# A change to a kernel

A Trainium2 kernel in raw Bass. Each change is traced through the code before it is run; then its result is given, and at the end why.

## The inputs

From the reference program:

~~~python
kernel_name = 'mk_vit_tower_cls_d1_tok_img1024_r4_543267'
~~~

The reference program's inputs, by name, type and shape:

~~~text
x: float32 [32, 3, 96, 96]
cls_tok: float32 [1, 1, 256]
L0_tok_cls_token: float32 [1, 1, 256]
L0_tok_cls_pos_embedding: float32 [1, 1, 256]
L0_tok_ln1_g: float32 [768]
L0_tok_ln1_b: float32 [768]
L0_tok_W: float32 [768, 256]
L0_tok_bias: float32 [256]
L0_tok_ln2_g: float32 [256]
L0_tok_ln2_b: float32 [256]
L0_attn_W: float32 [768, 256]
L0_attn_b: float32 [768]
L0_ffn_centroids: float32 [8, 256]
L0_ffn_ln_g: float32 [8, 256]
L0_ffn_ln_b: float32 [8, 256]
L0_ffn_w1: float32 [8, 1024, 256]
L0_ffn_b1: float32 [8, 1024]
L0_ffn_w2: float32 [8, 256, 1024]
L0_ffn_b2: float32 [8, 256]
~~~

## The kernel

This version passes the check below. Parts that the changes do not touch are left out, as marked.

~~~python
from contextlib import ExitStack
import numpy as np
import concourse.bass as bass
from concourse import mybir
F32 = mybir.dt.float32
I32 = mybir.dt.int32
ALU = mybir.AluOpType
ACT = mybir.ActivationFunctionType
AX = mybir.AxisListType
IMAGES, CHANNELS, SIDE, PATCH = 32, 3, 96, 16
GRID = SIDE // PATCH
PATCHES = GRID * GRID
PATCH_DIM = CHANNELS * PATCH * PATCH
D = 256
HEADS, HEAD_DIM = 16, 16
EXPERTS, HIDDEN = 8, 1024
EPS = 1e-5
TEMPERATURE = 10000.0
P = 128
T = PATCHES + 2
PER_TILE = 3
TT = PER_TILE * T
TP = PER_TILE * PATCHES
TILES = -(-IMAGES // PER_TILE)
LAST_IMAGES = IMAGES - (TILES - 1) * PER_TILE
TOKENS = IMAGES * T
KX = PATCH_DIM // P
KD = D // P
KF = HIDDEN // P
HC = P // HEAD_DIM
GROUPS = -(-HEADS // PER_TILE)
VW = HEAD_DIM + 1
MASKED = -1e30
SLOT_TILES = (TOKENS - EXPERTS) // P + EXPERTS
ROW = 2 * D + 8
NO_TOKEN = 4096.0
RING = 3
_WIDTHS = [("ident", P), ("before", P), ("iota", P), ("head_of_row", HC), ("head_in_stack", HEADS),
# ... lines 39 to 41 left out
COLS = {}
# ... lines 43 to 46 left out
TABLE = _at
def attention_tower(nc, x, tok_add, tok_add2, tok_gain, ln1_g, ln1_b, tok_w, tok_bias, wqk, wv, bqk, bv,
                    centroids, expert_cols, expert_b2, w1, w2, table, out):
    rows_dram = nc.dram_tensor("token_rows", (TOKENS, ROW), F32)
    with ExitStack() as ctx:
        def sb(name, shape, dt=F32):
            return ctx.enter_context(nc.sbuf_tensor(name, shape, dt))
        def sem(name):
            return ctx.enter_context(nc.semaphore(name))
        tab = sb("tab", [P, TABLE])
        ones = sb("ones", [P, P])
        w1_sb = sb("w1_sb", [P, EXPERTS, KD, HIDDEN])
        w2_sb = sb("w2_sb", [P, EXPERTS, KF, D])
        b2_sb = sb("b2_sb", [P, EXPERTS, D])
# ... lines 61 to 64 left out
        def sa(name, shape, dt=F32):
            return phase_a.enter_context(nc.sbuf_tensor(name, shape, dt))
# ... lines 67 to 112 left out
        tot = sb("tot", [P, EXPERTS, TILES])
        r_cmp = sb("r_cmp", [P, EXPERTS, TOKENS // P + 1])
        n_tiles = sb("n_tiles", [P, EXPERTS])
        tile_end = sb("tile_end", [P, EXPERTS])
# ... lines 117 to 123 left out
        row_hot = sb("row_hot", [P, TILES, P])
        slot = sb("slot", [P, SLOT_TILES])
        slot_m1 = sb("slot_m1", [P, SLOT_TILES])
        empty = sb("empty", [P, SLOT_TILES])
        gather_all = sb("gather_all", [P, SLOT_TILES], I32)
        scatter_all = sb("scatter_all", [P, SLOT_TILES], I32)
        e_cmp = sb("e_cmp", [P, SLOT_TILES, EXPERTS])
        e_sum = sb("e_sum", [P, SLOT_TILES])
        expert = sb("expert", [P, SLOT_TILES], I32)
        gather_idx = sb("gather_idx", [P, RING], I32)
        scatter_idx = sb("scatter_idx", [P, RING], I32)
        cur = sb("cur", [P, RING, 2 * KD + KF])
        rows = sb("rows", [P, RING, ROW])
        zT = sb("zT", [P, KD, P])
        hid = sb("hid", [P, HIDDEN])
        hidT = sb("hidT", [P, KF, P])
        y1 = sb("y1", [P, D])
        yout = sb("yout", [P, RING, D])
        ps = ctx.enter_context(nc.psum_tensor("ps", [P, 8, 512], F32))
        def c(name, n=P):
            a, w = COLS[name]
            return tab[0:n, a:a + w]
        ident = c("ident")
        def bank(n, width, parts=P, banks=1):
            return ps[0:parts, n:n + banks, :].rearrange("p b n -> p (b n)")[:, 0:width]
        p_xT = ps[:, 0:2, 0:3 * TP]
        p_v = bank(0, PER_TILE * D, TT, 2)
        p_z = bank(2, D, TT)
        p_hT = bank(3, KD * TT)
        p_aff = ps[0:TT, 2, 256:256 + EXPERTS]
        p_qk = bank(4, 4 * TT)
        p_o = bank(5, HEADS * VW, TT)
        p_s = ps[0:TT, 6:8, 0:HC * T]
        p_pT = [ps[0:TT, 6, 0:4 * TT], ps[0:TT, 7, 0:2 * TT]]
        p_count = bank(2, 2 * EXPERTS * TILES)
        p_slot = bank(4, SLOT_TILES)
        p_zT = bank(0, KD * P)
        p_up = bank(1, HIDDEN, P, 2)
        p_hidT = bank(5, KF * P, P, 2)
        p_down = bank(7, D)
        s_consts = sem("consts_loaded")
        s_w = sem("experts_loaded")
        s_set = sem("buffers_set")
        s_wfold = sem("tok_weights_scaled")
        s_lnb = sem("ln1_shift_spread")
        s_crow_ps = sem("tok_row_summed")
        s_crow = sem("tok_row_ready")
        s_shift = sem("shift_ready")
# ... lines 172 to 217 left out
        s_aff = sem("affinity_kept")
        s_amax = sem("affinity_max")
        s_aexp = sem("alpha_exp")
        s_ainc = sem("alpha_plus_one")
        s_alpha = sem("alpha_ready")
        s_stored = [sem("rows_stored_even"), sem("rows_stored_odd")]
        s_var = [sem(f"variance_eps_{n}") for n in range(5)]
        s_rstd = [sem(f"rstd_{n}") for n in range(5)]
        s_passed_dve = sem("waits_passed_vector")
        s_passed_pool = sem("waits_passed_pool")
        SETS = 5 + 3 + PER_TILE
        CONSTS = 16 * 15
        LN_X, LN_Z, LN_H, LN_H1, LN_XN = range(5)
        def in_loop(t):
            return not isinstance(t, int)
        def above_zero(count):
            return in_loop(count) or count > 0
        def lacks(t, ahead):
            return not in_loop(t) and not 0 <= t + ahead < TILES
        def last(t):
            return not in_loop(t) and t == TILES - 1
        PAIRS = (1, (TILES - 3) // 2)
        SLOT_RINGS = (1, (SLOT_TILES - RING) // RING)
        r_dve = sem("routing_step")
        s_hot = sem("onehot_ready")
        s_count = sem("counts_summed")
        s_rowhot = sem("slot_hots_ready")
        s_slotp = sem("slots_summed")
        s_route = sem("routing_ready")
        s_idx = sem("index_columns_ready")
        s_gather = [sem(f"rows_gathered_{n}") for n in range(RING)]
        s_scatter = [sem(f"rows_scattered_{n}") for n in range(RING)]
        s_cur = sem("expert_columns_ready")
        s_zTp = sem("zn_transposed")
        s_zTe = sem("zT_ready")
        s_up = sem("up_summed")
        s_hid = sem("hidden_kept")
        s_hidTp = sem("hidden_transposed")
        s_relu = sem("hidden_relu")
        s_down = sem("down_summed")
        s_y1 = sem("y_plus_b2")
        s_y = sem("y_ready")
        block = ctx.enter_context(nc.Block())
        @block.sync
        def _(sp):
            def load_x(j, b):
                t = 2 * j + b
                if above_zero(t - 1):
                    sp.wait_ge(s_xTp, t - 1)
                n = LAST_IMAGES * PATCHES if last(t) else TP
                sp.dma_start(xin[0:n, b, :], x[bass.ds(t * TP, n), :]).then_inc(s_x[b], 16)
            def load_expert(e):
                sp.dma_start(w1_sb[:, bass.ds(e, 1), :, :].rearrange("p e c n -> p (e c n)"),
                             w1[bass.ds(e * P, P), :]).then_inc(s_w, 16)
                sp.dma_start(w2_sb[:, bass.ds(e, 1), :, :].rearrange("p e c n -> p (e c n)"),
                             w2[bass.ds(e * P, P), :]).then_inc(s_w, 16)
            def store_rows(j, b):
                t = 2 * j + b
                sp.wait_ge(s_row, t + 1)
                sp.wait_ge(s_base, t + 1)
                sp.wait_ge(s_alpha, t + 1)
                n = LAST_IMAGES * T if last(t) else TT
                sp.dma_start(rows_dram[bass.ds(t * TT, n), :], rowbuf[0:n, b, :]).then_inc(s_stored[b], 16)
            def step(j, b):
                t = 2 * j + b
                if not lacks(t, 2):
                    load_x(j + 1, b)
                if in_loop(t) or t < EXPERTS:
                    load_expert(t)
                if not lacks(t, -1):
                    store_rows(j - 1 + b, 1 - b)
# ... lines 289 to 299 left out
        def _(pool):
            def inv_std(n, moments, t, parts=TT):
                pool.wait_ge(moments, t + 1)
                nc.gpsimd.tensor_tensor(var_eps[0:parts, n:n + 1], mv[0:parts, n, 1:2], eps_col[0:parts, :],
                                        ALU.add).then_inc(s_var[n], 1)
                pool.wait_ge(s_var[n], t + 1)
                nc.gpsimd.tensor_tensor(rstd[0:parts, n:n + 1], var_eps[0:parts, n:n + 1], half_col[0:parts, :],
                                        ALU.pow).then_inc(s_rstd[n], 1)
            def key_blocks(t):
                pool.wait_ge(s_k, t + 1)
                if above_zero(t):
                    pool.wait_ge(s_sp, t)
                for ch in range(KD):
                    for i in range(PER_TILE):
                        ins = nc.gpsimd.tensor_tensor(
                            kblk[:, ch, i, :, :],
                            kT[:, ch, i * T:(i + 1) * T].unsqueeze(1).to_broadcast([P, HC, T]),
                            c("head_of_row").unsqueeze(2).to_broadcast([P, HC, T]), ALU.mult)
                ins.then_inc(s_kblk, 1)
            def base(j, b):
                t = 2 * j + b
                pool.wait_ge(s_x2, t + 1)
                if above_zero(16 * j):
                    pool.wait_ge(s_stored[b], 16 * j)
                nc.gpsimd.tensor_tensor(rowbuf[:, b, D:2 * D], h1[:, :], xn[:, :], ALU.add).then_inc(s_base, 1)
            def value_bias(t, b):
                pool.wait_ge(s_h, t + 1)
                if above_zero(t - 1):
                    pool.wait_ge(s_h1, t - 1)
                nc.gpsimd.tensor_tensor(hb[:, b, :], h[:, :], bv_sb[:, :], ALU.add).then_inc(s_hb, 1)
            nc.gpsimd.memset(eps_col[:], EPS).then_inc(s_set, 1)
            nc.gpsimd.memset(half_col[:], -0.5).then_inc(s_set, 1)
            nc.gpsimd.memset(xT[:], 0.0).then_inc(s_set, 1)
            nc.gpsimd.memset(qT[:], 0.0).then_inc(s_set, 1)
            nc.gpsimd.memset(probT[:], 0.0).then_inc(s_set, 1)
            pool.wait_ge(s_set, SETS)
            pool.wait_ge(s_consts, CONSTS)
            inv_std(LN_X, s_xmv, 0, TP)
            inv_std(LN_Z, s_zmv, 0)
# ... lines 339 to 357 left out
            step(0, 1)
            with pool.Fori(*PAIRS) as j:
                step(j, 0)
                step(j, 1)
            for t in range(TILES - 3, TILES):
                step(t // 2, t % 2)
            inv_std(LN_H1, s_h1mv, TILES - 1)
            inv_std(LN_XN, s_x2mv, TILES - 1)
            base((TILES - 1) // 2, (TILES - 1) % 2)
            pool.wait_ge(s_stored[0], 16 * -(-TILES // 2))
            pool.wait_ge(s_stored[1], 16 * (TILES // 2))
            def gather(j, u):
                t = RING * j + u
                pool.wait_ge(s_idx, t + 1)
                if above_zero(t - RING + 1):
                    pool.wait_ge(s_y, t - RING + 1)
                pool.sem_inc(s_passed_pool, 1)
                nc.gpsimd.indirect_dma_start(
                    rows[:, u, :], None, rows_dram[:, :],
                    bass.IndirectOffsetOnAxis(ap=gather_idx[:, u:u + 1], axis=0)).then_inc(s_gather[u], 16)
            def scatter(j, u):
                t = RING * j + u
                pool.wait_ge(s_y, t + 1)
                pool.sem_inc(s_passed_pool, 1)
                nc.gpsimd.indirect_dma_start(
                    out, bass.IndirectOffsetOnAxis(ap=scatter_idx[:, u:u + 1], axis=0), yout[:, u, :], None,
                    bounds_check=TOKENS - 1, oob_is_err=False).then_inc(s_scatter[u], 16)
            def slot_step(j, u):
                scatter(j, u)
                t = RING * j + u
                if in_loop(t) or t + RING < SLOT_TILES:
                    gather(j + 1, u)
            for u in range(RING):
                gather(0, u)
            for u in range(RING):
                slot_step(0, u)
            with pool.Fori(*SLOT_RINGS) as j:
                for u in range(RING):
                    slot_step(j, u)
            for t in range(SLOT_RINGS[1] * RING, SLOT_TILES):
                slot_step(t // RING, t % RING)
            for u in range(RING):
                pool.wait_ge(s_scatter[u], 16 * len(range(u, SLOT_TILES, RING)))
        @block.scalar
        def _(act):
            small = [(tab[:, :], table), (ln1[:, 0, :], ln1_g), (ln1[:, 1, :], ln1_b),
                     (tokw[:, :, :].rearrange("p c n -> p (c n)"), tok_w), (tok_row[:, :], tok_bias.partition_broadcast(TT)),
                     (gain[:, :], tok_gain), (shift[:, :], tok_add), (shift2[:, :], tok_add2),
                     (wqk_sb[:, :, :].rearrange("p c n -> p (c n)"), wqk), (bqk_sb[:, :], bqk),
                     (wv_sb[:, :, :].rearrange("p c n -> p (c n)"), wv), (bv_sb[:, :], bv.partition_broadcast(TT)),
                     (cent_sb[:, :, :].rearrange("p c n -> p (c n)"), centroids),
                     (cols_sb[:, :, :].rearrange("p e n -> p (e n)"), expert_cols),
                     (b2_sb[:, :, :].rearrange("p e n -> p (e n)"), expert_b2.partition_broadcast(P))]
            assert CONSTS == 16 * len(small)
            for to, source in small:
                act.dma_start(to, source).then_inc(s_consts, 16)
            def x_out(t):
                act.wait_ge(s_xTp, t + 1)
                if above_zero(t):
                    act.wait_ge(s_zp, t)
                for g in range(2):
                    ins = nc.scalar.activation(
                        xT[:, 3 * g:3 * g + 3, :].rearrange("p c (i k) -> p c i k", i=PER_TILE)[:, :, :, 2:T],
                        p_xT[:, g, :].rearrange("p (c i k) -> p c i k", c=3, i=PER_TILE), ACT.Copy)
                ins.then_inc(s_xT, 1)
            def h_out(t):
                act.wait_ge(s_hTp, t + 1)
                if above_zero(t):
                    act.wait_ge(s_vp, t)
                for k in range(KD):
                    source = p_hT[:, k * TT:(k + 1) * TT].rearrange("p (i k) -> p i k", i=PER_TILE)
                    ins = nc.scalar.activation(
                        hT[:, k], source.unsqueeze(2).to_broadcast([P, PER_TILE, PER_TILE, T]), ACT.Copy)
                ins.then_inc(s_hT, 1)
            def k_out(t):
                act.wait_ge(s_qkp, t + 1)
                if above_zero(t):
                    act.wait_ge(s_kblk, t)
                for ch in range(KD):
                    ins = nc.scalar.activation(kT[:, ch, :], p_qk[:, (KD + ch) * TT:(KD + ch + 1) * TT],
                                               ACT.Identity, bias=bqk_sb[:, KD + ch:KD + ch + 1])
                ins.then_inc(s_k, 1)
            def q_out(t):
                if above_zero(t):
                    act.wait_ge(s_sp, t)
                blocks = qT[:, :, :].rearrange("p c (i s) -> p c i s", i=PER_TILE)[:, :, :, 0:T]
                for ch in range(KD):
                    ins = nc.scalar.activation(
                        blocks[:, ch], p_qk[:, ch * TT:(ch + 1) * TT].rearrange("p (i k) -> p i k", i=PER_TILE),
                        ACT.Identity, bias=bqk_sb[:, ch:ch + 1], scale=float(HEAD_DIM) ** -0.5)
                ins.then_inc(s_q, 1)
            def exps(t):
                act.wait_ge(s_sub, t + 1)
                nc.scalar.activation(prob[:, :, :], prob[:, :, :], ACT.Exp).then_inc(s_exp, 1)
            def prob_out(t):
                act.wait_ge(s_pTp, t + 1)
                if above_zero(t):
                    act.wait_ge(s_o, t)
                blocks = probT[:, :, :].rearrange("p g (i s) -> p g i s", i=PER_TILE)[:, :, :, 0:T]
                nc.scalar.activation(blocks[:, 0:4], p_pT[0].rearrange("p (g i k) -> p g i k", g=4, i=PER_TILE), ACT.Copy)
                nc.scalar.activation(blocks[:, 4], p_pT[1][:, 0:TT].rearrange("p (i k) -> p i k", i=PER_TILE), ACT.Copy)
                nc.scalar.activation(blocks[0:T, 5], p_pT[1][0:T, TT:2 * TT].rearrange("p (i k) -> p i k", i=PER_TILE),
                                     ACT.Copy).then_inc(s_pT, 1)
            def xn_out(t):
                act.wait_ge(s_xnTp, t + 1)
                if above_zero(t):
                    act.wait_ge(s_affp, t)
                nc.scalar.activation(xnT[:, :, :].rearrange("p c n -> p (c n)"), p_hT, ACT.Copy).then_inc(s_xnT, 1)
            def alpha_exp(t):
                act.wait_ge(s_amax, t + 1)
                nc.scalar.activation(aexp[:, :], amax[:, :], ACT.Exp, scale=-1.0).then_inc(s_aexp, 1)
            act.wait_ge(s_set, SETS)
            act.wait_ge(s_consts, CONSTS)
            x_out(0)
            h_out(0)
# ... lines 473 to 487 left out
            step(0, 1)
            with act.Fori(*PAIRS) as j:
                step(j, 0)
                step(j, 1)
            for t in range(TILES - 3, TILES):
                step(t // 2, t % 2)
            xn_out(TILES - 1)
            alpha_exp(TILES - 1)
            def slot_step(j, u):
                t = RING * j + u
                act.wait_ge(s_hidTp, t + 1)
                act.wait_ge(s_cur, t + 1)
                if above_zero(t):
                    act.wait_ge(s_down, t)
                for k in range(KF):
                    nc.scalar.activation(hidT[:, k, :], p_hidT[:, k * P:(k + 1) * P], ACT.Relu,
                                         bias=cur[:, u, 2 * KD + k:2 * KD + k + 1]).then_inc(s_relu, 1)
            for u in range(RING):
                slot_step(0, u)
            with act.Fori(*SLOT_RINGS) as j:
                for u in range(RING):
                    slot_step(j, u)
            for t in range(SLOT_RINGS[1] * RING, SLOT_TILES):
                slot_step(t // RING, t % RING)
        @block.tensor
        def _(pe):
            def x_turn(t, b):
                pe.wait_ge(s_xn, t + 1)
                if above_zero(t - 1):
                    pe.wait_ge(s_v, t - 1)
                for k in range(KX):
                    ins = nc.tensor.transpose(p_xT[:, k // 3, (k % 3) * TP:(k % 3 + 1) * TP],
                                              xin[:, b, k * P:(k + 1) * P], ident[0:TP, 0:TP])
                ins.then_inc(s_xTp, 1)
            def embed(t):
                pe.wait_ge(s_xT, t + 1)
                if above_zero(t):
                    pe.wait_ge(s_z, t)
                if above_zero(t - 2):
                    pe.wait_ge(s_aff, t - 2)
                for k in range(KX):
                    ins = nc.tensor.matmul(p_z, xT[:, k, :], tokw[:, k, :], start=k == 0, stop=k == KX - 1)
                ins.then_inc(s_zp, 1)
            def h_turn(t):
                pe.wait_ge(s_hn, t + 1)
                if above_zero(t - 1):
                    pe.wait_ge(s_xnT, t - 1)
                for k in range(KD):
                    ins = nc.tensor.transpose(p_hT[:, k * TT:(k + 1) * TT], hn[:, k * P:(k + 1) * P], ident[0:TT, 0:TT])
                ins.then_inc(s_hTp, 1)
            def project_qk(t):
                pe.wait_ge(s_hT, t + 1)
                if above_zero(t):
                    pe.wait_ge(s_q, t)
                if above_zero(t):
                    pe.wait_ge(s_k, t)
                for m in range(2 * KD):
                    for k in range(KD):
                        ins = nc.tensor.matmul(p_qk[:, m * TT:(m + 1) * TT], wqk_sb[:, k, m * P:(m + 1) * P],
                                               hT[:, k, :, 0, :], start=k == 0, stop=k == KD - 1)
                ins.then_inc(s_qkp, 1)
            def project_v(t):
                pe.wait_ge(s_xT, t + 2 if in_loop(t) else min(t + 2, TILES))
                for i in range(PER_TILE):
                    for k in range(KD):
                        ins = nc.tensor.matmul(
                            p_v[:, i * D:(i + 1) * D],
                            hT[:, k, i, :, :].rearrange("p r k -> p (r k)"),
                            wv_sb[:, k, :], start=k == 0, stop=k == KD - 1)
                ins.then_inc(s_vp, 1)
            def scores(t):
                pe.wait_ge(s_q, t + 1)
                pe.wait_ge(s_kblk, t + 1)
                if above_zero(t):
                    pe.wait_ge(s_pT, t)
                for ch in range(KD):
                    for i in range(PER_TILE):
                        ins = nc.tensor.matmul(p_s[:, ch, :], qT[:, ch, i * TT:(i + 1) * TT],
                                               kblk[:, ch, i, :, :].rearrange("p a k -> p (a k)"),
                                               start=i == 0, stop=i == PER_TILE - 1)
                ins.then_inc(s_sp, 1)
            def prob_turn(t):
                pe.wait_ge(s_exp, t + 1)
                flat = prob[:, :, :].rearrange("p a k -> p (a k)")
                for g in range(GROUPS):
                    n = min(TT, HEADS * T - g * TT)
                    ins = nc.tensor.transpose(p_pT[g // 4][0:n, (g % 4) * TT:(g % 4 + 1) * TT],
                                              flat[:, g * TT:g * TT + n], ident[0:TT, 0:TT])
                ins.then_inc(s_pTp, 1)
# ... lines 577 to 591 left out
            def xn_turn(t):
                pe.wait_ge(s_x2, t + 1)
                pe.wait_ge(s_hT, t + 2 if in_loop(t) else min(t + 2, TILES))
                for k in range(KD):
                    ins = nc.tensor.transpose(p_hT[:, k * TT:(k + 1) * TT], xn[:, k * P:(k + 1) * P], ident[0:TT, 0:TT])
                ins.then_inc(s_xnTp, 1)
            def affinity(t):
                pe.wait_ge(s_xnT, t + 1)
                pe.wait_ge(s_z, t + 3 if in_loop(t) else min(t + 3, TILES))
                for k in range(KD):
                    ins = nc.tensor.matmul(p_aff, xnT[:, k, :], cent_sb[:, k, :], start=k == 0, stop=k == KD - 1)
                ins.then_inc(s_affp, 1)
# ... lines 604 to 632 left out
            step(0, 1)
            with pe.Fori(*PAIRS) as j:
                step(j, 0)
                step(j, 1)
# ... lines 637 to 640 left out
            ET = EXPERTS * TILES
            hot = onehot[0:TT, :, :].rearrange("p e t -> p (e t)")
            pe.wait_ge(s_hot, 1)
            nc.tensor.matmul(p_count[0:TT, 0:ET], c("before", TT)[:, 0:TT], hot, start=True, stop=True)
            nc.tensor.matmul(p_count[:, ET:2 * ET], ones[0:TT, :], hot, start=True, stop=True).then_inc(s_count, 1)
            pe.wait_ge(s_rowhot, 1)
            for t in range(TILES):
                ins = nc.tensor.matmul(p_slot, row_hot[0:TT, t, :], tile_hot[0:TT, t, :],
                                       start=t == 0, stop=t == TILES - 1)
            ins.then_inc(s_slotp, 1)
            def zn_turn(j, u):
                t = RING * j + u
                pe.wait_ge(s_gather[u], 16 * (j + 1))
                if above_zero(t):
                    pe.wait_ge(s_zTe, t)
                for k in range(KD):
                    ins = nc.tensor.transpose(p_zT[:, k * P:(k + 1) * P], rows[:, u, k * P:(k + 1) * P], ident)
                ins.then_inc(s_zTp, 1)
            def up(t):
                e = pe.value_load(expert[0:1, bass.ds(t, 1)], min_val=0, max_val=EXPERTS - 1)
                pe.wait_ge(s_zTe, t + 1)
                if above_zero(t):
                    pe.wait_ge(s_hid, t)
                for n in range(HIDDEN // 512):
                    for k in range(KD):
                        ins = nc.tensor.matmul(
                            p_up[:, n * 512:(n + 1) * 512], zT[:, k, :],
                            w1_sb[:, bass.ds(e, 1), k, n * 512:(n + 1) * 512].rearrange("p e n -> p (e n)"),
                            start=k == 0, stop=k == KD - 1)
                ins.then_inc(s_up, 1)
            def hidden_turn(t):
                pe.wait_ge(s_hid, t + 1)
                if above_zero(KF * t):
                    pe.wait_ge(s_relu, KF * t)
                for k in range(KF):
                    ins = nc.tensor.transpose(p_hidT[:, k * P:(k + 1) * P], hid[:, k * P:(k + 1) * P], ident)
                ins.then_inc(s_hidTp, 1)
            def down(t):
                e = pe.value_load(expert[0:1, bass.ds(t, 1)], min_val=0, max_val=EXPERTS - 1)
                if above_zero(t):
                    pe.wait_ge(s_y1, t)
                for k in range(KF):
                    pe.wait_ge(s_relu, KF * t + k + 1)
                    ins = nc.tensor.matmul(p_down, hidT[:, k, :],
                                           w2_sb[:, bass.ds(e, 1), k, :].rearrange("p e n -> p (e n)"),
                                           start=k == 0, stop=k == KF - 1)
                ins.then_inc(s_down, 1)
            pe.wait_ge(s_w, 16 * 2 * EXPERTS)
            pe.wait_ge(s_route, 1)
            zn_turn(0, 0)
            up(0)
            zn_turn(0, 1)
            def slot_step(j, u):
                t = RING * j + u
                hidden_turn(t)
                if in_loop(t) or t + 1 < SLOT_TILES:
                    up(t + 1)
                if in_loop(t) or t + 2 < SLOT_TILES:
                    zn_turn(j + (u + 2) // RING, (u + 2) % RING)
                down(t)
            for u in range(RING):
                slot_step(0, u)
            with pe.Fori(*SLOT_RINGS) as j:
                for u in range(RING):
                    slot_step(j, u)
            for t in range(SLOT_RINGS[1] * RING, SLOT_TILES):
                slot_step(t // RING, t % RING)
        @block.vector
        def _(dve):
            def moments(n, ready, s_stat, s_mv, t, pieces, parts=TT):
                for i, piece in enumerate(pieces):
                    ins = nc.vector.bn_stats(stats[0:parts, n, i, :], piece)
                ins.then_inc(s_stat, 1)
                dve.wait_ge(s_stat, t + 1)
                dve.sem_inc(s_passed_dve, 1)
                nc.vector.bn_aggr(mv[0:parts, n, :],
                                  stats[0:parts, n, 0:len(pieces), :].rearrange("p a s -> p (a s)")).then_inc(s_mv, 1)
            def normalise(to, source, n, t, parts=TT):
                dve.wait_ge(s_rstd[n], t + 1)
                return nc.vector.tensor_scalar(to, source, mv[0:parts, n, 0:1], rstd[0:parts, n:n + 1],
                                               ALU.subtract, ALU.mult)
            def x_moments(j, b):
                t = 2 * j + b
                dve.wait_ge(s_x[b], 16 * (j + 1))
                half = PATCH_DIM // 2
                moments(LN_X, None, s_xstat, s_xmv, t, [xin[:, b, 0:half], xin[:, b, half:PATCH_DIM]], TP)
            def x_norm(t, b):
                normalise(xin[:, b, :], xin[:, b, :], LN_X, t, TP).then_inc(s_xn, 1)
            def z_moments(t):
                dve.wait_ge(s_zp, t + 1)
                nc.vector.tensor_tensor(z[:, :], p_z, tok_row[:, :], ALU.add).then_inc(s_z, 1)
                dve.wait_ge(s_z, t + 1)
                moments(LN_Z, None, s_zstat, s_zmv, t, [z[:, :]])
            def h_moments(t):
                normalise(z[:, :], z[:, :], LN_Z, t).then_inc(s_zn, 1)
                dve.wait_ge(s_zn, t + 1)
                nc.vector.tensor_tensor(z[:, :], z[:, :], gain[:, :], ALU.mult).then_inc(s_zg, 1)
                dve.wait_ge(s_zg, t + 1)
                if above_zero(t):
                    dve.wait_ge(s_hb, t)
                nc.vector.tensor_tensor(h[:, :], z[:, :], shift[:, :], ALU.add).then_inc(s_h, 1)
                dve.wait_ge(s_h, t + 1)
                moments(LN_H, None, s_hstat, s_hmv, t, [h[:, :]])
            def h_norm(t):
                if above_zero(t):
                    dve.wait_ge(s_hTp, t)
                normalise(hn[:, :], h[:, :], LN_H, t).then_inc(s_hn, 1)
            def v_out(t):
                dve.wait_ge(s_vp, t + 1)
                if above_zero(t):
                    dve.wait_ge(s_o, t)
                nc.vector.tensor_tensor(
                    vblk[:, :, :, 0:HEAD_DIM], p_v.rearrange("p (i a d) -> p i a d", i=PER_TILE, a=HEADS),
                    c("head_in_stack", TT).unsqueeze(1).unsqueeze(3).to_broadcast([TT, PER_TILE, HEADS, HEAD_DIM]),
                    ALU.mult).then_inc(s_v, 1)
            def softmax_in(t):
# ... lines 757 to 759 left out
                nc.vector.tensor_tensor(
                    prob[:, :, :].rearrange("p (c a) k -> p c a k", c=KD), p_s.rearrange("p c (a k) -> p c a k", a=HC),
                    c("causal", TT).unsqueeze(1).unsqueeze(1).to_broadcast([TT, KD, HC, T]), ALU.add).then_inc(s_sm, 1)
                dve.wait_ge(s_sm, t + 1)
                nc.vector.tensor_reduce(smax[:, :], prob[:, :, :], AX.X, ALU.max).then_inc(s_smax, 1)
# ... lines 765 to 768 left out
            def h1_moments(t, b):
# ... lines 770 to 779 left out
                dve.wait_ge(s_hb, t + 1)
                nc.vector.tensor_tensor(h1[:, :], h1[:, :], hb[:, b, :], ALU.add).then_inc(s_h1, 1)
                dve.wait_ge(s_h1, t + 1)
                moments(LN_H1, None, s_h1stat, s_h1mv, t, [h1[:, :]])
            def xn_moments(t):
                if above_zero(t):
                    dve.wait_ge(s_xnTp, t)
                if above_zero(t):
                    dve.wait_ge(s_base, t)
                normalise(xn[:, :], h1[:, :], LN_H1, t).then_inc(s_x2, 1)
                dve.wait_ge(s_x2, t + 1)
                moments(LN_XN, None, s_x2stat, s_x2mv, t, [xn[:, :]])
            def zn_row(j, b):
                t = 2 * j + b
                if above_zero(16 * j):
                    dve.wait_ge(s_stored[b], 16 * j)
                normalise(rowbuf[:, b, 0:D], xn[:, :], LN_XN, t).then_inc(s_row, 1)
            def keep_affinity(t):
                dve.wait_ge(s_affp, t + 1)
                nc.vector.tensor_copy(aff_all[0:TT, bass.ds(t, 1), :].rearrange("p t e -> p (t e)"), p_aff)\
                    .then_inc(s_aff, 1)
                dve.wait_ge(s_aff, t + 1)
                if above_zero(t):
                    dve.wait_ge(s_aexp, t)
                dve.sem_inc(s_passed_dve, 1)
                nc.vector.tensor_reduce(amax[:, :], aff_all[0:TT, bass.ds(t, 1), :].rearrange("p t e -> p (t e)"),
                                        AX.X, ALU.max).then_inc(s_amax, 1)
            def alpha(t, b):
                dve.wait_ge(s_aexp, t + 1)
                nc.vector.tensor_scalar(ainc[:, :], aexp[:, :], 1.0, None, ALU.add).then_inc(s_ainc, 1)
                dve.wait_ge(s_ainc, t + 1)
                nc.vector.reciprocal(rowbuf[:, b, 2 * D:2 * D + 1], ainc[:, :]).then_inc(s_alpha, 1)
# ... lines 812 to 816 left out
            nc.vector.tensor_copy(ln1_bcast[:, :, :], ln1[:, 1, :].unsqueeze(2).to_broadcast([P, KX, TT])).then_inc(s_lnb, 1)
            nc.vector.tensor_tensor(shift[:, :], shift[:, :], shift2[:, :], ALU.add).then_inc(s_shift, 1)
            nc.vector.tensor_scalar(bqk_sb[:, 0:KD], bqk_sb[:, 0:KD], float(HEAD_DIM) ** -0.5, None, ALU.mult)\
                .then_inc(s_set, 1)
            dve.wait_ge(s_crow_ps, 1)
            nc.vector.tensor_tensor(tok_row[:, :], p_z, tok_row[:, :], ALU.add).then_inc(s_crow, 1)
            for k in range(KX):
                ins = nc.vector.tensor_scalar(tokw[:, k, :], tokw[:, k, :], ln1[:, 0, k:k + 1], None, ALU.mult)
# ... lines 825 to 872 left out
            def then(ins):
                steps[0] += 1
                ins.then_inc(r_dve, 1)
                dve.wait_ge(r_dve, steps[0])
            def wide(ap, shape, *axes):
                for a in axes:
                    ap = ap.unsqueeze(a)
                return ap.to_broadcast(shape)
            ET = EXPERTS * TILES
# ... lines 882 to 908 left out
            then(nc.vector.tensor_tensor(place[0:TT], place[0:TT], onehot[0:TT], ALU.mult))
            then(nc.vector.tensor_reduce(pos[0:TT, :], place[0:TT].rearrange("p e t -> p t e"), AX.X, ALU.add))
            shape = [TT, TILES, SLOT_TILES - 1]
            then(nc.vector.tensor_tensor(r_ge[0:TT], wide(pos[0:TT, :], shape, 2), wide(c("ge_slots", TT), shape, 1),
                                         ALU.is_ge))
            then(nc.vector.tensor_reduce(slot_tile[0:TT, :], r_ge[0:TT], AX.X, ALU.add))
            then(nc.vector.scalar_tensor_tensor(slot_row[0:TT, :], slot_tile[0:TT, :], -float(P), pos[0:TT, :],
                                                ALU.mult, ALU.add))
            shape = [TT, TILES, SLOT_TILES]
            then(nc.vector.tensor_tensor(tile_hot[0:TT], wide(slot_tile[0:TT, :], shape, 2),
                                         wide(c("tile_no", TT), shape, 1), ALU.is_equal))
            then(nc.vector.tensor_tensor(tile_hot[0:TT], tile_hot[0:TT], wide(c("token", TT), shape, 2), ALU.mult))
            for t in range(TILES):
                ins = nc.vector.tensor_scalar(row_hot[0:TT, t, :], c("iota", TT), slot_row[0:TT, t:t + 1], None,
                                              ALU.is_equal)
            ins.then_inc(s_rowhot, 1)
            shape = [P, SLOT_TILES, EXPERTS]
            then(nc.vector.tensor_tensor(e_cmp[:, :, :], wide(c("tile_no"), shape, 2), wide(tile_end[:, :], shape, 1),
                                         ALU.is_ge))
            then(nc.vector.tensor_reduce(e_sum[:, :], e_cmp[:, :, :], AX.X, ALU.add))
            then(nc.vector.tensor_scalar(expert[:, :], e_sum[:, :], EXPERTS - 1.0, None, ALU.min))
            dve.wait_ge(s_slotp, 1)
            then(nc.vector.tensor_copy(slot[:, :], p_slot))
            then(nc.vector.tensor_scalar(gather_all[:, :], slot[:, :], 1.0, 0.0, ALU.subtract, ALU.max))
            then(nc.vector.tensor_scalar(empty[:, :], slot[:, :], 0.5, NO_TOKEN, ALU.is_lt, ALU.mult))
            then(nc.vector.tensor_scalar(slot_m1[:, :], slot[:, :], 1.0, None, ALU.subtract))
            then(nc.vector.tensor_tensor(scatter_all[:, :], slot_m1[:, :], empty[:, :], ALU.add))
            nc.vector.tensor_copy(slot_m1[:, :], slot_m1[:, :]).then_inc(s_route, 1)
            def columns(j, u):
                t = RING * j + u
                if above_zero(16 * j):
                    dve.wait_ge(s_gather[u], 16 * j)
                if above_zero(16 * j):
                    dve.wait_ge(s_scatter[u], 16 * j)
                nc.vector.tensor_copy(gather_idx[:, u:u + 1], gather_all[:, bass.ds(t, 1)])
                nc.vector.tensor_copy(scatter_idx[:, u:u + 1], scatter_all[:, bass.ds(t, 1)]).then_inc(s_idx, 1)
                e = dve.value_load(expert[0:1, bass.ds(t, 1)], min_val=0, max_val=EXPERTS - 1)
                if above_zero(KF * (t - RING + 1)):
                    dve.wait_ge(s_relu, KF * (t - RING + 1))
                nc.vector.tensor_copy(cur[:, u, :], cols_sb[:, bass.ds(e, 1), :].rearrange("p e n -> p (e n)"))\
                    .then_inc(s_cur, 1)
                return e
            def z_out(t, u):
                dve.wait_ge(s_zTp, t + 1)
                dve.wait_ge(s_cur, t + 1)
                if above_zero(t):
                    dve.wait_ge(s_up, t)
                for k in range(KD):
                    ins = nc.vector.tensor_scalar(zT[:, k, :], p_zT[:, k * P:(k + 1) * P], cur[:, u, k:k + 1],
                                                  cur[:, u, KD + k:KD + k + 1], ALU.mult, ALU.add)
                ins.then_inc(s_zTe, 1)
            def hidden_out(t):
                dve.wait_ge(s_up, t + 1)
                if above_zero(t):
                    dve.wait_ge(s_hidTp, t)
                nc.vector.tensor_copy(hid[:, :], p_up).then_inc(s_hid, 1)
            def finish(j, u):
                t = RING * j + u
                e = dve.value_load(expert[0:1, bass.ds(t, 1)], min_val=0, max_val=EXPERTS - 1)
                dve.wait_ge(s_down, t + 1)
                if above_zero(t):
                    dve.wait_ge(s_y, t)
                nc.vector.tensor_tensor(y1[:, :], p_down, b2_sb[:, bass.ds(e, 1), :].rearrange("p e n -> p (e n)"),
                                        ALU.add).then_inc(s_y1, 1)
                dve.wait_ge(s_y1, t + 1)
                dve.wait_ge(s_gather[u], 16 * (j + 1))
                if above_zero(16 * j):
                    dve.wait_ge(s_scatter[u], 16 * j)
                nc.vector.scalar_tensor_tensor(yout[:, u, :], y1[:, :], rows[:, u, 2 * D:2 * D + 1],
                                               rows[:, u, D:2 * D], ALU.mult, ALU.add).then_inc(s_y, 1)
            for u in range(RING):
                columns(0, u)
            z_out(0, 0)
            hidden_out(0)
            z_out(1, 1)
            def slot_step(j, u):
                t = RING * j + u
                whole = in_loop(t)
                if whole or t + 1 < SLOT_TILES:
                    hidden_out(t + 1)
                if whole or t + 2 < SLOT_TILES:
                    z_out(t + 2, (u + 2) % RING)
                finish(j, u)
                if whole or t + RING < SLOT_TILES:
                    columns(j + 1, u)
            for u in range(RING):
                slot_step(0, u)
            with dve.Fori(*SLOT_RINGS) as j:
                for u in range(RING):
                    slot_step(j, u)
            for t in range(SLOT_RINGS[1] * RING, SLOT_TILES):
                slot_step(t // RING, t % RING)
def _table():
    t = np.zeros((P, TABLE), np.float32)
    p = np.arange(P)[:, None]
    def put(name, value):
        a, w = COLS[name]
        t[:, a:a + w] = value
    put("ident", p == np.arange(P))
    put("before", p < np.arange(P))
    put("iota", np.arange(P))
# ... lines 1010 to 1012 left out
    token = np.arange(TILES) * TT + p
    put("token", (token + 1) * (token < TOKENS))
    put("live", token < TOKENS)
    put("ge_slots", P * np.arange(1, SLOT_TILES))
    put("gt_slots", P * np.arange(TOKENS // P + 1))
    put("tile_no", np.arange(SLOT_TILES))
    put("rank", EXPERTS - np.arange(EXPERTS))
    put("restart", np.tile(np.arange(TILES) > 0, EXPERTS))
    return t
def _positions():
    ys, xs = np.meshgrid(np.arange(GRID), np.arange(GRID), indexing="ij")
    omega = np.arange(D // 4, dtype=np.float32) / np.float32(D // 4 - 1)
    omega = (np.float32(1.0) / np.float32(TEMPERATURE) ** omega).astype(np.float32)
    ys = ys.reshape(-1)[:, None].astype(np.float32) * omega
    xs = xs.reshape(-1)[:, None].astype(np.float32) * omega
    return np.concatenate([np.sin(xs), np.cos(xs), np.sin(ys), np.cos(ys)], axis=1).astype(np.float32)
def _chunks(a):
    return np.ascontiguousarray(a.reshape(-1, P, a.shape[-1]).transpose(1, 0, 2).reshape(P, -1))
def kernel(x, cls_tok, L0_tok_cls_token, L0_tok_cls_pos_embedding, L0_tok_ln1_g, L0_tok_ln1_b, L0_tok_W,
# ... lines 1032 to 1037 left out
    def row(a):
        return np.asarray(a).reshape(1, -1)
    def image_rows(first, second, patch):
        patch = np.broadcast_to(patch, (PATCHES, D))
        return np.tile(np.concatenate([first, second, patch]), (PER_TILE, 1))
# ... lines 1043 to 1071 left out
    for name, a in inputs.items():
        a = np.ascontiguousarray(a)
        arrays[f"in_{name}"] = a
        aps[name] = nc.dram_tensor(f"in_{name}", a.shape, mybir.dt.from_np(a.dtype), kind="ExternalInput").ap()
    out = nc.dram_tensor("out", (TOKENS, D), F32, kind="ExternalOutput").ap()
# ... lines 1077 to 1080 left out
~~~

## The check

Each version is built for the chip and then run in the instruction-level simulator with its race detector on. The run must end, and the outputs must be finite and agree with the reference within bounds. A version can fail by a data race, a semaphore race, a deadlock, NaN or inf, wrong values, a read of memory that it has not written, or a refusal by the build. The simulator fills memory that was never written with NaN and refuses most reads of bytes that still belong to an earlier tile.

## Change 1, to the kernel above

~~~diff
--- before.py
+++ after.py
@@ -130,12 +130,11 @@
         e_cmp = sb("e_cmp", [P, SLOT_TILES, EXPERTS])
         e_sum = sb("e_sum", [P, SLOT_TILES])
         expert = sb("expert", [P, SLOT_TILES], I32)
-        gather_idx = sb("gather_idx", [P, RING], I32)
-        scatter_idx = sb("scatter_idx", [P, RING], I32)
         cur = sb("cur", [P, RING, 2 * KD + KF])
         rows = sb("rows", [P, RING, ROW])
         zT = sb("zT", [P, KD, P])
-        hid = sb("hid", [P, HIDDEN])
+        w1_cur = sb("w1_cur", [P, RING, KD, HIDDEN])
+        b2_cur = sb("b2_cur", [P, RING, D])
         hidT = sb("hidT", [P, KF, P])
         y1 = sb("y1", [P, D])
         yout = sb("yout", [P, RING, D])
@@ -158,8 +157,7 @@
         p_count = bank(2, 2 * EXPERTS * TILES)
         p_slot = bank(4, SLOT_TILES)
         p_zT = bank(0, KD * P)
-        p_up = bank(1, HIDDEN, P, 2)
-        p_hidT = bank(5, KF * P, P, 2)
+        p_hidT = bank(1, KF * P, P, 2)
         p_down = bank(7, D)
         s_consts = sem("consts_loaded")
         s_w = sem("experts_loaded")
@@ -224,7 +222,6 @@
         s_var = [sem(f"variance_eps_{n}") for n in range(5)]
         s_rstd = [sem(f"rstd_{n}") for n in range(5)]
         s_passed_dve = sem("waits_passed_vector")
-        s_passed_pool = sem("waits_passed_pool")
         SETS = 5 + 3 + PER_TILE
         CONSTS = 16 * 15
         LN_X, LN_Z, LN_H, LN_H1, LN_XN = range(5)
@@ -244,15 +241,14 @@
         s_rowhot = sem("slot_hots_ready")
         s_slotp = sem("slots_summed")
         s_route = sem("routing_ready")
-        s_idx = sem("index_columns_ready")
         s_gather = [sem(f"rows_gathered_{n}") for n in range(RING)]
         s_scatter = [sem(f"rows_scattered_{n}") for n in range(RING)]
         s_cur = sem("expert_columns_ready")
         s_zTp = sem("zn_transposed")
         s_zTe = sem("zT_ready")
+        s_w1cur = sem("expert_w1_ready")
+        s_b2cur = sem("expert_b2_ready")
         s_up = sem("up_summed")
-        s_hid = sem("hidden_kept")
-        s_hidTp = sem("hidden_transposed")
         s_relu = sem("hidden_relu")
         s_down = sem("down_summed")
         s_y1 = sem("y_plus_b2")
@@ -366,36 +362,22 @@
             base((TILES - 1) // 2, (TILES - 1) % 2)
             pool.wait_ge(s_stored[0], 16 * -(-TILES // 2))
             pool.wait_ge(s_stored[1], 16 * (TILES // 2))
-            def gather(j, u):
-                t = RING * j + u
-                pool.wait_ge(s_idx, t + 1)
+            def gather(t):
                 if above_zero(t - RING + 1):
                     pool.wait_ge(s_y, t - RING + 1)
-                pool.sem_inc(s_passed_pool, 1)
                 nc.gpsimd.indirect_dma_start(
-                    rows[:, u, :], None, rows_dram[:, :],
-                    bass.IndirectOffsetOnAxis(ap=gather_idx[:, u:u + 1], axis=0)).then_inc(s_gather[u], 16)
-            def scatter(j, u):
-                t = RING * j + u
+                    rows[:, t % RING, :], None, rows_dram[:, :],
+                    bass.IndirectOffsetOnAxis(ap=gather_all[:, t:t + 1], axis=0)).then_inc(s_gather[t % RING], 16)
+            pool.wait_ge(s_route, 1)
+            for t in range(RING):
+                gather(t)
+            for t in range(SLOT_TILES):
+                if t + RING < SLOT_TILES:
+                    gather(t + RING)
                 pool.wait_ge(s_y, t + 1)
-                pool.sem_inc(s_passed_pool, 1)
                 nc.gpsimd.indirect_dma_start(
-                    out, bass.IndirectOffsetOnAxis(ap=scatter_idx[:, u:u + 1], axis=0), yout[:, u, :], None,
-                    bounds_check=TOKENS - 1, oob_is_err=False).then_inc(s_scatter[u], 16)
-            def slot_step(j, u):
-                scatter(j, u)
-                t = RING * j + u
-                if in_loop(t) or t + RING < SLOT_TILES:
-                    gather(j + 1, u)
-            for u in range(RING):
-                gather(0, u)
-            for u in range(RING):
-                slot_step(0, u)
-            with pool.Fori(*SLOT_RINGS) as j:
-                for u in range(RING):
-                    slot_step(j, u)
-            for t in range(SLOT_RINGS[1] * RING, SLOT_TILES):
-                slot_step(t // RING, t % RING)
+                    out, bass.IndirectOffsetOnAxis(ap=scatter_all[:, t:t + 1], axis=0), yout[:, t % RING, :], None,
+                    bounds_check=TOKENS - 1, oob_is_err=False).then_inc(s_scatter[t % RING], 16)
             for u in range(RING):
                 pool.wait_ge(s_scatter[u], 16 * len(range(u, SLOT_TILES, RING)))
         @block.scalar
@@ -495,11 +477,13 @@
             alpha_exp(TILES - 1)
             def slot_step(j, u):
                 t = RING * j + u
-                act.wait_ge(s_hidTp, t + 1)
+                act.wait_ge(s_up, KF * t + KF // 2)
                 act.wait_ge(s_cur, t + 1)
                 if above_zero(t):
                     act.wait_ge(s_down, t)
                 for k in range(KF):
+                    if k == KF // 2:
+                        act.wait_ge(s_up, KF * (t + 1))
                     nc.scalar.activation(hidT[:, k, :], p_hidT[:, k * P:(k + 1) * P], ACT.Relu,
                                          bias=cur[:, u, 2 * KD + k:2 * KD + k + 1]).then_inc(s_relu, 1)
             for u in range(RING):
@@ -656,25 +640,16 @@
                 for k in range(KD):
                     ins = nc.tensor.transpose(p_zT[:, k * P:(k + 1) * P], rows[:, u, k * P:(k + 1) * P], ident)
                 ins.then_inc(s_zTp, 1)
-            def up(t):
-                e = pe.value_load(expert[0:1, bass.ds(t, 1)], min_val=0, max_val=EXPERTS - 1)
+            def up(t, u):
                 pe.wait_ge(s_zTe, t + 1)
-                if above_zero(t):
-                    pe.wait_ge(s_hid, t)
-                for n in range(HIDDEN // 512):
+                pe.wait_ge(s_w1cur, t + 1)
+                for m in range(KF):
+                    if m % (KF // 2) == 0 and above_zero(KF * t):
+                        pe.wait_ge(s_relu, KF * (t - 1) + m + KF // 2)
                     for k in range(KD):
-                        ins = nc.tensor.matmul(
-                            p_up[:, n * 512:(n + 1) * 512], zT[:, k, :],
-                            w1_sb[:, bass.ds(e, 1), k, n * 512:(n + 1) * 512].rearrange("p e n -> p (e n)"),
-                            start=k == 0, stop=k == KD - 1)
-                ins.then_inc(s_up, 1)
-            def hidden_turn(t):
-                pe.wait_ge(s_hid, t + 1)
-                if above_zero(KF * t):
-                    pe.wait_ge(s_relu, KF * t)
-                for k in range(KF):
-                    ins = nc.tensor.transpose(p_hidT[:, k * P:(k + 1) * P], hid[:, k * P:(k + 1) * P], ident)
-                ins.then_inc(s_hidTp, 1)
+                        ins = nc.tensor.matmul(p_hidT[:, m * P:(m + 1) * P], w1_cur[:, u, k, m * P:(m + 1) * P],
+                                               zT[:, k, :], start=k == 0, stop=k == KD - 1)
+                    ins.then_inc(s_up, 1)
             def down(t):
                 e = pe.value_load(expert[0:1, bass.ds(t, 1)], min_val=0, max_val=EXPERTS - 1)
                 if above_zero(t):
@@ -688,13 +663,12 @@
             pe.wait_ge(s_w, 16 * 2 * EXPERTS)
             pe.wait_ge(s_route, 1)
             zn_turn(0, 0)
-            up(0)
+            up(0, 0)
             zn_turn(0, 1)
             def slot_step(j, u):
                 t = RING * j + u
-                hidden_turn(t)
                 if in_loop(t) or t + 1 < SLOT_TILES:
-                    up(t + 1)
+                    up(t + 1, (u + 1) % RING)
                 if in_loop(t) or t + 2 < SLOT_TILES:
                     zn_turn(j + (u + 2) // RING, (u + 2) % RING)
                 down(t)
@@ -936,40 +910,32 @@
             nc.vector.tensor_copy(slot_m1[:, :], slot_m1[:, :]).then_inc(s_route, 1)
             def columns(j, u):
                 t = RING * j + u
-                if above_zero(16 * j):
-                    dve.wait_ge(s_gather[u], 16 * j)
-                if above_zero(16 * j):
-                    dve.wait_ge(s_scatter[u], 16 * j)
-                nc.vector.tensor_copy(gather_idx[:, u:u + 1], gather_all[:, bass.ds(t, 1)])
-                nc.vector.tensor_copy(scatter_idx[:, u:u + 1], scatter_all[:, bass.ds(t, 1)]).then_inc(s_idx, 1)
                 e = dve.value_load(expert[0:1, bass.ds(t, 1)], min_val=0, max_val=EXPERTS - 1)
-                if above_zero(KF * (t - RING + 1)):
+                if above_zero(t - RING + 1):
                     dve.wait_ge(s_relu, KF * (t - RING + 1))
                 nc.vector.tensor_copy(cur[:, u, :], cols_sb[:, bass.ds(e, 1), :].rearrange("p e n -> p (e n)"))\
                     .then_inc(s_cur, 1)
-                return e
+                nc.vector.tensor_copy(b2_cur[:, u, :], b2_sb[:, bass.ds(e, 1), :].rearrange("p e n -> p (e n)"))\
+                    .then_inc(s_b2cur, 1)
+                nc.vector.tensor_copy(w1_cur[:, u, :, :].rearrange("p c n -> p (c n)"),
+                                      w1_sb[:, bass.ds(e, 1), :, :].rearrange("p e c n -> p (e c n)"))\
+                    .then_inc(s_w1cur, 1)
             def z_out(t, u):
                 dve.wait_ge(s_zTp, t + 1)
                 dve.wait_ge(s_cur, t + 1)
                 if above_zero(t):
-                    dve.wait_ge(s_up, t)
+                    dve.wait_ge(s_up, KF * t)
                 for k in range(KD):
                     ins = nc.vector.tensor_scalar(zT[:, k, :], p_zT[:, k * P:(k + 1) * P], cur[:, u, k:k + 1],
                                                   cur[:, u, KD + k:KD + k + 1], ALU.mult, ALU.add)
                 ins.then_inc(s_zTe, 1)
-            def hidden_out(t):
-                dve.wait_ge(s_up, t + 1)
-                if above_zero(t):
-                    dve.wait_ge(s_hidTp, t)
-                nc.vector.tensor_copy(hid[:, :], p_up).then_inc(s_hid, 1)
             def finish(j, u):
                 t = RING * j + u
-                e = dve.value_load(expert[0:1, bass.ds(t, 1)], min_val=0, max_val=EXPERTS - 1)
                 dve.wait_ge(s_down, t + 1)
+                dve.wait_ge(s_b2cur, t + 1)
                 if above_zero(t):
                     dve.wait_ge(s_y, t)
-                nc.vector.tensor_tensor(y1[:, :], p_down, b2_sb[:, bass.ds(e, 1), :].rearrange("p e n -> p (e n)"),
-                                        ALU.add).then_inc(s_y1, 1)
+                nc.vector.tensor_tensor(y1[:, :], p_down, b2_cur[:, u, :], ALU.add).then_inc(s_y1, 1)
                 dve.wait_ge(s_y1, t + 1)
                 dve.wait_ge(s_gather[u], 16 * (j + 1))
                 if above_zero(16 * j):
@@ -979,17 +945,13 @@
             for u in range(RING):
                 columns(0, u)
             z_out(0, 0)
-            hidden_out(0)
             z_out(1, 1)
             def slot_step(j, u):
                 t = RING * j + u
-                whole = in_loop(t)
-                if whole or t + 1 < SLOT_TILES:
-                    hidden_out(t + 1)
-                if whole or t + 2 < SLOT_TILES:
+                if in_loop(t) or t + 2 < SLOT_TILES:
                     z_out(t + 2, (u + 2) % RING)
                 finish(j, u)
-                if whole or t + RING < SLOT_TILES:
+                if in_loop(t) or t + RING < SLOT_TILES:
                     columns(j + 1, u)
             for u in range(RING):
                 slot_step(0, u)
~~~

### Trace

1. The hunks in order.
 - SBUF: `gather_idx`, `scatter_idx` and `hid` go. `w1_cur [P, 3, 2, 1024]` and `b2_cur [P, 3, 256]` come.
 - PSUM: `p_up` (banks 1-2) goes, and `p_hidT` moves from banks 5-6 to banks 1-2.
 - Semaphores: `s_passed_pool`, `s_idx`, `s_hid` and `s_hidTp` go. `s_w1cur` and `s_b2cur` come. `s_up` now counts 8 per tile.
 - Pool: the loop is unrolled, offsets are read straight from `gather_all` and `scatter_all`, and gather(t+3) is issued before scatter(t).
 - ACT: waits on `s_up` at two half-tile points.
 - PE: `up(t, u)` writes the transposed hidden directly from `w1_cur`, and `hidden_turn` goes.
 - DVE: `columns` copies `cur`, `b2_cur` and `w1_cur`, `hidden_out` goes, and `finish` reads `b2_cur`.

2. Constants. T = 38, TOKENS = 1216, TILES = 11, SLOT_TILES = 1208//128 + 8 = 17, KD = 2, KF = 8, RING = 3. SLOT_RINGS = (1, 4), so tiles 0-2 are peeled, 3-11 looped and 12-16 peeled.

3. Space. `w1_cur` takes 3*2*1024*4 = 24576 bytes per partition and `b2_cur` takes 3072. Gone are 4096 + 12 + 12. The growth is 23528 bytes. Resident weights are 65536 + 65536 + 8192 = 139264. The visible slot buffers are `rows` 6240, `row_hot` 5632, `hidT` 4096, `yout` 3072, `zT` and `y1` 1024 each, and the small routing ones. With the new pair these are about 50 to 55 KB, giving near 200 KB against about 208 KiB. The table and some buffers are left out, so no exact total can be formed. Nothing printed shows an overflow.

4. Is the new matmul the right product? `w1_cur[:, u, k, m*P:(m+1)*P]` is stationary, [128 inputs, 128 hidden], and `zT[:, k, :]` is moving, [128 inputs, 128 tokens]. The output is [hidden chunk m, tokens], the layout that the old transpose left in `p_hidT`. The bias `cur[:, u, 2*KD+k]` is per hidden row. `start=k == 0` clears bits across the bank, but chunks m run one after another and each is complete before the next starts, so no open sum is lost. Values are right.

5. Banks between PE and ACT. Chunks 0-3 lie in bank 1 and 4-7 in bank 2. For t = 1, `up` waits `s_relu` at 8*0 + 0 + 4 = 4 before bank 1 and at 8 before bank 2. ACT for t = 0 waits `s_up` at 4, reads bank 1, then waits at 8 and reads bank 2. For t = 5: PE waits 36 and 40, and ACT waits 44 and 48. For t = 16: PE waits 124 and 128, ACT 132 and 136. Each engine is off a bank before the other enters it.

6. One of the earlier users of banks 1-2: `p_count` sits in bank 2 and is read by DVE before `s_route`. PE passes `pe.wait_ge(s_route, 1)` before `up(0, 0)`. Settled.

7. Does the pipeline hang? PE issues zn 0, up 0, zn 1, then up 1, zn 2, down 0. up 1 needs `s_zTe` 2. DVE's z_out(1) needs `s_zTp` 2 and `s_up` 8, both given by earlier PE work. up 1 needs relu 4 and 8 from ACT tile 0, which has no `s_down` wait. ACT tile 1 needs `s_down` 1, and down 0 follows up 1, which needs only tile 0's relus. In slot 1, up 2 needs relu 12 and 16 from ACT tile 1, free after down 0. down 1 needs `s_y1` 1 from finish(0), which follows z_out(2); z_out(2) needs `s_up` 16 and zn 2. In slot t = 14, up 15 and zn 16 are issued; in slot 15, up 16; slot 16 only down. No cycle.

8. `zT` reuse: z_out(t) waits `s_up` at 8t, meaning all of up(t-1) is complete. `p_zT` reuse waits `s_zTe` t, unchanged.

9. Slot reuse in `columns`. For t = 3 the wait is `s_relu` 8*(3-2) = 8, so tile 0's relus are done, and those follow the matmuls of up(0). `w1_cur[:, 0]` and `cur[:, 0]` are therefore free. `b2_cur[:, 0]` was read by finish(0), whose `s_y1` wait was already passed on DVE. The last call is for t = 16, waiting 112 = tiles 0-13. Clean.

10. Pool. `gather_all` and `scatter_all` are written with `then`, which waits for each on DVE before the `s_route` copy is issued. Pool waits `s_route` 1. gather(3) overwrites `rows[:, 0]` after `s_y` 1, and finish(0) is the last reader. scatter(3) follows `s_y` 4; finish(3) waited `s_scatter[0]` at 16. The increments on each slot's semaphore are separated. With the index ring gone, its `s_gather` and `s_scatter` waits in `columns` protected only the index columns; `yout` keeps its own wait in `finish`.

11. Who fills what the new copies read? `b2_sb` and `cols_sb` arrive under `s_consts`, which the phase before already uses. The new copy
 `nc.vector.tensor_copy(w1_cur..., w1_sb[:, bass.ds(e, 1), :, :]...)`
 reads `w1_sb`. Those bytes are written by the sync queue in `load_expert`, with `.then_inc(s_w, 16)`. The only printed wait on it is PE's `pe.wait_ge(s_w, 16 * 2 * EXPERTS)`, before `zn_turn(0, 0)`. Previously only PE read `w1_sb`.

12. Does DVE gain that order by another path before `columns(0, 0)`? Its last PE wait there is `s_slotp`, raised by matmuls that PE issues before its own `s_w` wait. The first event after PE's `s_w` wait that reaches DVE is `s_zTp`, in z_out(0), after all three peeled `columns`. So the first three copies have no link to `s_w`.

13. Could the store waits stand in? `zn_row` for t = 10 waits `s_stored[0]` at 80, the store of tile 8, issued on the same sync queue after the last load at t = 7. The Trainium skill's DMA page says completion is not FIFO per issuing engine, and that a reader must wait on the semaphore of the DMA it depends on. The increment of the store also counts other transfers' engines, not the load's. It is no declared order for `w1_sb`. DVE's left-out lines could hold an `s_w` wait, but no DVE access before this change needed one.

14. The new buffers may share bytes with phase-A buffers, since `phase_a` is a separate stack; its placement and close are left out, so nothing is concluded there.

15. Weighing. The arithmetic, the bank handoff and the pipeline close. The open fault is `columns(0, 0)` to `columns(0, 2)` reading `w1_sb` on DVE against the expert-load DMAs with only PE waiting on `s_w`. In time the loads probably have landed, so values would look right; the race detector should report the unordered write and read. The forecast is a data race, with the main doubt being an unseen wait or queue order credited by the detector.

Verdict before the run: it fails with a data race (chance of passing: 22 in 100).

### Result

The version failed with a data race.

~~~text
RaceCondition: Single-core race (core 0)
READ(w1_sb) without proper synchronization with prior op WRITE(w1_sb) that updates experts_loaded to 16, but this READ only waited on experts_loaded >= 0. The prior op is SDMA packets on HWDGE queue of SP (qSPDynamicHW) engines 0,1,2,3,4,5,6,7,8,9,10,11,12,13,14,15 (#3 on engine 0).
Prior Instruction I-56 :  SP DMACopy out=[dt.float32@w1_sb_set:[[16384, 128], [1, 2048]]] in=[dt.float32@in_w1_set:[[2048, 128], [1, 2048]]] queue=qSPDynamicHW mode=Copy oob_is_err=True cce_op=AluOpType.bypass single_packet=False ant_dge_precooked=True  update:S[experts_loaded]+=16
Current Instruction I-3449 : DVE TensorCopy out=[dt.float32@w1_cur_set:[[6144, 128], [1, 2048]]] in=[dt.float32@w1_sb_set:R[DVE_tmp_3454][[16384, 128], [1, 2048]]]  update:S[expert_w1_ready]++1
~~~

## Trying a fix

Steps 11 and 12 found this fault. I-56 is an SP load that updates `experts_loaded`, `s_w`, to 16; I-3449 is the DVE `w1_cur` copy, credited with `experts_loaded` >= 0. DVE needs the full 256 before `columns(0, 0)`; one wait there also covers every later copy.

~~~diff
--- before.py
+++ after.py
@@ -943,4 +943,5 @@
                 nc.vector.scalar_tensor_tensor(yout[:, u, :], y1[:, :], rows[:, u, 2 * D:2 * D + 1],
                                                rows[:, u, D:2 * D], ALU.mult, ALU.add).then_inc(s_y, 1)
+            dve.wait_ge(s_w, 16 * 2 * EXPERTS)
             for u in range(RING):
                 columns(0, u)
~~~

Eight experts with two loads each raise `s_w` by 16 * 2 * 8 = 256, so the wait covers every write of `w1_sb` before DVE's first copy. The loads wait on nothing from the slot phase, so no cycle forms, and no space is added. The remaining risk is a hidden second race: `w1_cur` may reuse bytes of earlier buffers, such as one still read by the last row store, and that placement is left out. A pass is more likely. Chance of passing: 79 in 100.

The patched version passed the check.

The patched version passes, which confirms the missing wait. It was not run on a chip. The wait cures the fault: 256 takes in all sixteen loads, and it stands before the first copy. The Vector engine's first slot copies can no longer start while a load is in flight, and nothing of the change is taken back. The shared bytes that the forecast feared rested on left-out lines, and no race over them showed.

## Why change 1 failed

The deciding rule, from the Trainium skill's DMA page, is that data has landed only when the full completion count has arrived. Before the change only the PE read the expert weights in `w1_sb`, behind its own full wait. On a chip the moved read is equally unordered; the loads were issued long before, so stale bytes are unlikely in practice (not run).

The trace in hindsight. Steps 11 and 12 decided it.

Step 13 reaches the right end with one false sentence: "The increment of the store also counts other transfers' engines, not the load's." The tile-8 store has 114 rows, so by the DMA page's rule it runs on 6 engines, the lowest numbered, which are among the 16 that the message lists for the load. Its strongly ordered increments cover earlier load writes on those 6, and not those on the other 10.

Step 13's doubt about an unseen DVE wait is settled by ">= 0". The open points of steps 3 and 14, space and shared bytes, which rested on left-out lines, are settled for the simulator by the pass of the patched version.

To carry over. When a read of a DMA-loaded buffer moves to another engine, check that the new engine itself waits for the load's full semaphore count, or receives a signal raised after another engine's such wait, before its first read, including the reads peeled ahead of the loop.
